# A change to a kernel

A Trainium2 kernel in Tile for eight cores. Each change is traced through the code before it is run; then its result is given, and at the end why.

## The inputs

From the reference program:

~~~python
kernel_name = 'mk_decoder_postln_d1_seqx_r8_56c187'
~~~

The reference program's inputs, by name, type and shape, before any split over the cores:

~~~text
x: bfloat16 [16, 128, 128]
ctx_1024: bfloat16 [16, 128, 128]
L0_attn_W_Q: bfloat16 [16, 64, 128]
L0_attn_b_Q: bfloat16 [16, 64]
L0_attn_W_K: bfloat16 [16, 64, 128]
L0_attn_b_K: bfloat16 [16, 64]
L0_attn_W_V: bfloat16 [16, 64, 128]
L0_attn_b_V: bfloat16 [16, 64]
L0_attn_W_O: bfloat16 [16, 128, 64]
L0_attn_b_O: bfloat16 [128]
L0_xattn_Wq: bfloat16 [1024, 128]
L0_xattn_bq: bfloat16 [1024]
L0_xattn_Wk: bfloat16 [1024, 128]
L0_xattn_bk: bfloat16 [1024]
L0_xattn_Wv: bfloat16 [1024, 128]
L0_xattn_bv: bfloat16 [1024]
L0_xattn_Wo: bfloat16 [128, 1024]
L0_xattn_bo: bfloat16 [128]
L0_ffn_routing_token: bfloat16 [128]
L0_ffn_light_gamma: bfloat16 [128]
L0_ffn_light_w1: bfloat16 [128, 64]
L0_ffn_light_b1: bfloat16 [64]
L0_ffn_light_w2: bfloat16 [64, 128]
L0_ffn_light_b2: bfloat16 [128]
L0_ffn_heavy_gamma: bfloat16 [128]
L0_ffn_heavy_w1: bfloat16 [128, 512]
L0_ffn_heavy_b1: bfloat16 [512]
L0_ffn_heavy_w2: bfloat16 [512, 128]
L0_ffn_heavy_b2: bfloat16 [128]
~~~

## The kernel

This version passes the check below. Lines that stand in the diff are not repeated here, as marked.

~~~python
from concourse import mybir, bass
# ... lines 2 to 14 stand in the diff
def kernel(tc, ins, outs):
    nc = tc.nc
    V, S, G, PE = nc.vector, nc.scalar, nc.gpsimd, nc.tensor
    out = outs[0][:, :, :]
    ins = {k: v[tuple([slice(None)] * len(v.shape))] for k, v in ins.items()}
    with tc.sbuf_pool(name="sb", bufs=1) as sb, tc.psum_pool(name="ps", bufs=1) as ps:
        def big(name, dt=F32, shape=(128, 1024)):
            return ps.tile(list(shape), dt, name=name, tag="big", bufs=3)
        def small(name, dt=F32, shape=(128, 512)):
            return ps.tile(list(shape), dt, name=name, tag="sm", bufs=2)
        def cp(eng, o, i):
            if eng is S:
# ... lines 27 to 303 stand in the diff
            cc.remote_dma_broadcast_einops(every[:], y[:].rearrange("p b d -> p (b d)"), remote_sem=recv,
                                           repeat="R p f -> S p R f")
            cc.wait_inc(recv, 16, acquire=[every[:]])
        nc.sync.dma_start(out=out.rearrange("(r b) s d -> s (r b) d", r=8),
                          in_=every[:].rearrange("p r (b d) -> p (r b) d", d=128))
~~~

## The check

Each version is built for the chip and then run in the instruction-level simulator with its race detector on. The run must end, and the outputs must be finite and agree with the reference within bounds. A version can fail by a data race, a semaphore race, a deadlock, NaN or inf, wrong values, a read of memory that it has not written, or a refusal by the build. The simulator fills memory that was never written with NaN and refuses most reads of bytes that still belong to an earlier tile. Tile gives a tile its slot at its first write; tiles of one tag take their slots in the order in which the code first writes them, while other ready work may be reordered; a deadlock over slots is found when the kernel is built.

## Change 1, to the kernel above

~~~diff
--- before.py
+++ after.py
@@ -2,13 +2,15 @@
 from concourse.masks import make_identity
 BF = mybir.dt.bfloat16
 F32 = mybir.dt.float32
+I32 = mybir.dt.int32
 ACT = mybir.ActivationFunctionType
 ALU = mybir.AluOpType
 AX = mybir.AxisListType
 NB = 2
-T = 128
-D = 128
 BIG = 1.0e30
+SHIFT = 40.0
+LO, HI = 1.0e-30, 1.0e30
+CH = ((0, 1, 4, 5), (2, 3, 6, 7))
 def input_shard_spec():
     sh = (("core_a", "core_b", "hbm"), None, None)
     return {"x": sh, "ctx_1024": sh}
@@ -27,277 +29,365 @@
                 S.copy(o, i)
             else:
                 V.tensor_copy(o, i)
+        def tload(name, src, eng, shape=(128, 1024), part=None):
+            t = sb.tile(list(shape), BF, name=name)
+            eng.dma_start_transpose(out=t[:], in_=src)
+            return t
         def load(name, shape, src, eng):
             t = sb.tile(shape, BF, name=name)
             eng.dma_start(out=t[:], in_=src)
             return t
-        x_sb = load("x_sb", [128, NB, D], ins["x"].rearrange("b s d -> s b d"), nc.sync)
-        wn = {}
-        def load_w(key, src, eng):
-            wn[key] = load("wn_" + key, [128, 8, 128], src, eng)
-        load_w("q", ins["L0_attn_W_Q"].rearrange("(c i) k d -> (i k) c d", i=2), nc.scalar)
-        load_w("k", ins["L0_attn_W_K"].rearrange("(c i) k d -> (i k) c d", i=2), nc.sync)
-        load_w("v", ins["L0_attn_W_V"].rearrange("(c i) k d -> (i k) c d", i=2), nc.scalar)
-        ctx_sb = load("ctx_sb", [128, NB, D], ins["ctx_1024"].rearrange("b s d -> s b d"), nc.sync)
-        wo_n = load("wo_n", [128, 16, 64], ins["L0_attn_W_O"].rearrange("h d k -> d h k"), nc.sync)
-        load_w("xk", ins["L0_xattn_Wk"].rearrange("(c p) d -> p c d", p=128), nc.scalar)
-        load_w("xv", ins["L0_xattn_Wv"].rearrange("(c p) d -> p c d", p=128), nc.sync)
-        load_w("xq", ins["L0_xattn_Wq"].rearrange("(c p) d -> p c d", p=128), nc.scalar)
+        R = sb.tile([128, 128], BF, name="R")
+        V.memset(R[:], 0.0)
+        warm = sb.tile([128, 512], BF, name="warm")
+        V.memset(warm[:], 0.0)
+        xT = tload("xT", ins["x"].rearrange("b s d -> (b s) d"), nc.sync, (128, 256))
+        wqT = tload("wqT", ins["L0_attn_W_Q"].rearrange("h k d -> (h k) d"), nc.scalar)
+        wkT = tload("wkT", ins["L0_attn_W_K"].rearrange("h k d -> (h k) d"), nc.sync)
+        wvT = tload("wvT", ins["L0_attn_W_V"].rearrange("h k d -> (h k) d"), nc.scalar)
+        bqT = load("bqT", [128, 8], ins["L0_attn_b_Q"].rearrange("(c i) k -> (i k) c", i=2), nc.sync)
+        ctxT = tload("ctxT", ins["ctx_1024"].rearrange("b s d -> (b s) d"), nc.sync, (128, 256))
+        xkwT = tload("xkwT", ins["L0_xattn_Wk"], nc.sync)
+        xvwT = tload("xvwT", ins["L0_xattn_Wv"], nc.sync)
+        woT = sb.tile([128, 8, 128], BF, name="woT")
+        for i in range(2):
+            nc.sync.dma_start_transpose(out=woT[64 * i:64 * i + 64].rearrange("p c d -> p (c d)"),
+                                        in_=ins["L0_attn_W_O"][8 * i:8 * i + 8].rearrange("h d k -> (h d) k"))
+        xqwT = tload("xqwT", ins["L0_xattn_Wq"], nc.sync)
         xwo_n = load("xwo_n", [128, 1024], ins["L0_xattn_Wo"], nc.sync)
-        w1h = load("w1h", [128, 512], ins["L0_ffn_heavy_w1"], nc.scalar)
-        w1l = load("w1l", [128, 64], ins["L0_ffn_light_w1"], nc.scalar)
+        w1h = load("w1h", [128, 512], ins["L0_ffn_heavy_w1"], nc.sync)
         w2h = load("w2h", [128, 4, 128], ins["L0_ffn_heavy_w2"].rearrange("(c p) d -> p c d", p=128), nc.sync)
-        w2l = load("w2l", [64, 128], ins["L0_ffn_light_w2"], nc.sync)
-        def padded(name, cols):
-            t = sb.tile([128, cols], BF, name=name)
-            G.memset(t[:], 0.0)
-            return t
-        bq = padded("bq", 128)
-        bk = padded("bk", 128)
-        bv = padded("bv", 1024)
-        xbq = padded("xbq", 128)
-        xbk = padded("xbk", 128)
-        xbv = padded("xbv", 128)
-        b1h = padded("b1h", 128)
-        b1l = padded("b1l", 64)
-        fin = padded("fin", 4 * 128)
-        nc.sync.dma_start(out=bq[0:8, :], in_=ins["L0_attn_b_Q"].rearrange("(c i) k -> c (i k)", i=2))
-        nc.sync.dma_start(out=bk[0:8, :], in_=ins["L0_attn_b_K"].rearrange("(c i) k -> c (i k)", i=2))
-        nc.sync.dma_start(out=bv[0:1, :], in_=ins["L0_attn_b_V"].rearrange("h k -> (h k)").unsqueeze(0))
-        for t, nm in ((xbq, "L0_xattn_bq"), (xbk, "L0_xattn_bk"), (xbv, "L0_xattn_bv")):
-            for j in range(2):
-                nc.scalar.dma_start(out=t[0:16, 64 * j:64 * j + 64], in_=ins[nm].rearrange("(h k) -> h k", k=64))
-        nc.sync.dma_start(out=fin[0:1, 0:128], in_=ins["L0_attn_b_O"].unsqueeze(0))
-        nc.sync.dma_start(out=fin[0:1, 128:256], in_=ins["L0_xattn_bo"].unsqueeze(0))
-        nc.sync.dma_start(out=fin[0:1, 256:384], in_=ins["L0_ffn_light_b2"].unsqueeze(0))
-        nc.sync.dma_start(out=fin[0:1, 384:512], in_=ins["L0_ffn_heavy_b2"].unsqueeze(0))
-        nc.scalar.dma_start(out=b1h[0:4, :], in_=ins["L0_ffn_heavy_b1"].rearrange("(c p) -> c p", p=128))
-        nc.scalar.dma_start(out=b1l[0:1, :], in_=ins["L0_ffn_light_b1"].unsqueeze(0))
-        gam = sb.tile([128, 2], BF, name="gam")
-        nc.sync.dma_start(out=gam[:, 0:1], in_=ins["L0_ffn_light_gamma"].unsqueeze(1))
-        nc.sync.dma_start(out=gam[:, 1:2], in_=ins["L0_ffn_heavy_gamma"].unsqueeze(1))
+        r_bq, r_xbk, r_xbv, r_xbq, r_bv, r_b1, r_fin, r_gam = 0, 0, 16, 32, 40, 48, 53, 57
+        def row(r0, n, src, c0=0, c1=128):
+            G.dma_start(out=R[r0:r0 + n, c0:c1], in_=src)
+        for i in range(2):
+            row(r_xbk, 16, ins["L0_xattn_bk"].rearrange("(h k) -> h k", k=64), 64 * i, 64 * i + 64)
+        for i in range(2):
+            row(r_xbv, 16, ins["L0_xattn_bv"].rearrange("(h k) -> h k", k=64), 64 * i, 64 * i + 64)
+        for i in range(2):
+            row(r_bv, 8, ins["L0_attn_b_V"][8 * i:8 * i + 8], 64 * i, 64 * i + 64)
+        row(r_fin + 0, 1, ins["L0_attn_b_O"].unsqueeze(0))
+        row(r_xbq, 8, ins["L0_xattn_bq"].rearrange("(h k) -> h k", k=128))
+        row(r_fin + 1, 1, ins["L0_xattn_bo"].unsqueeze(0))
+        row(r_gam + 0, 1, ins["L0_ffn_heavy_gamma"].unsqueeze(0))
+        row(r_gam + 1, 1, ins["L0_ffn_light_gamma"].unsqueeze(0))
+        row(r_b1, 4, ins["L0_ffn_heavy_b1"].rearrange("(c p) -> c p", p=128))
+        row(r_b1 + 4, 1, ins["L0_ffn_light_b1"].unsqueeze(0), 0, 64)
+        row(r_fin + 2, 1, ins["L0_ffn_heavy_b2"].unsqueeze(0))
+        row(r_fin + 3, 1, ins["L0_ffn_light_b2"].unsqueeze(0))
+        w1l = sb.tile([128, 128], BF, name="w1l")
+        w2l = sb.tile([128, 128], BF, name="w2l")
         ident = sb.tile([128, 128], BF, name="ident")
         make_identity(nc, ident[:])
-        ones = sb.tile([128, 128], BF, name="ones")
+        G.memset(w1l[:], 0.0)
+        G.memset(w2l[:], 0.0)
+        G.dma_start(out=w1l[:, 0:64], in_=ins["L0_ffn_light_w1"])
+        G.dma_start(out=w2l[0:64, :], in_=ins["L0_ffn_light_w2"])
+        nshift = sb.tile([128, 1], F32, name="nshift")
+        V.memset(nshift[:], -SHIFT)
+        mhalf = sb.tile([128, 2], F32, name="mhalf")
+        G.memset(mhalf[:], -0.5)
+        ones = sb.tile([128, 2], F32, name="ones")
         G.memset(ones[:], 1.0)
-        one0 = sb.tile([128, 128], BF, name="one0")
-        G.memset(one0[:], 0.0)
-        G.memset(one0[0:1, :], 1.0)
-        ind = sb.tile([128, 16, 128], BF, name="ind")
-        G.memset(ind[:], 0.0)
-        G.affine_select(out=ind[:], in_=ind[:], compare_op=ALU.not_equal, fill=1.0, base=0,
-                        pattern=[[-1, 16], [0, 128]], channel_multiplier=1)
-        ml = sb.tile([128, 16, 8], BF, name="ml")
-        G.memset(ml[:], 0.0)
-        G.affine_select(out=ml[:], in_=ml[:], compare_op=ALU.not_equal, fill=1.0, base=0,
-                        pattern=[[0, 16], [-1, 8]], channel_multiplier=1)
-        mr = sb.tile([128, 64, 8], BF, name="mr")
-        G.memset(mr[:], -BIG)
-        G.affine_select(out=mr[:], in_=mr[:], compare_op=ALU.not_equal, fill=0.0, base=0,
-                        pattern=[[0, 64], [-1, 8]], channel_multiplier=1)
-        def transpose8(name, src, eng):
-            p = small(name + "_p", BF, (128, 1024))
-            o = sb.tile([128, 1024], BF, name=name)
-            for c in range(8):
-                PE.transpose(p[:, c * 128:(c + 1) * 128], src(c), ident[:])
-            cp(eng, o[:], p[:])
-            return o
-        def transpose2(name, src, eng):
-            p = small(name + "_p", BF, (128, 256))
-            o = sb.tile([128, 256], BF, name=name)
-            for b in range(NB):
-                PE.transpose(p[:, b * 128:(b + 1) * 128], src(b), ident[:])
-            cp(eng, o[:], p[:])
-            return o
-        xT = transpose2("xT", lambda b: x_sb[:, b, :], V)
-        wqT = transpose8("wqT", lambda c: wn["q"][:, c, :], V)
-        wkT = transpose8("wkT", lambda c: wn["k"][:, c, :], V)
-        wvT = transpose8("wvT", lambda c: wn["v"][:, c, :], V)
-        def proj_self(name, wT, bias, engs):
-            o = sb.tile([128, 8, 256], BF, name=name)
-            for g in range(2):
-                p = big(name + "_p")
-                for j in range(2):
-                    pj = p[:, j * 512:(j + 1) * 512]
-                    c0 = g * 4 + j * 2
-                    PE.matmul(pj, bias[:], ind[:, c0:c0 + 2, :].unsqueeze(2).to_broadcast([128, 2, 2, 128]),
-                              start=True, stop=True, skip_group_check=True)
-                    for c in range(2):
-                        PE.matmul(p[:, j * 512 + c * 256:j * 512 + (c + 1) * 256],
-                                  wT[:, (c0 + c) * 128:(c0 + c + 1) * 128], xT[:],
-                                  start=False, stop=True, skip_group_check=True)
-                cp(engs[g], o[:, g * 4:(g + 1) * 4, :].rearrange("p c t -> p (c t)"), p[:])
-            return o
-        qT = proj_self("qT", wqT, bq, (V, S))
-        kT = proj_self("kT", wkT, bk, (V, S))
-        v_sb = sb.tile([128, NB, 1024], BF, name="v_sb")
-        for b in range(NB):
+        v_sb = sb.tile([128, NB, 16, 66], BF, name="v_sb")
+        xv = sb.tile([128, NB, 16, 66], BF, name="xv")
+        G.memset(v_sb[:, :, :, 64:66], 1.0)
+        G.memset(xv[:, :, :, 64:66], 1.0)
+        scr = sb.tile([128, 2], F32, name="scr")
+        S.activation(scr[:, 0:1], nshift[:], ACT.Exp)
+        mr8 = sb.tile([128, 8], BF, name="mr8")
+        V.tensor_scalar(mr8[:], ident[:, 0:8], 1.0, BIG, op0=ALU.subtract, op1=ALU.mult)
+        mlt = sb.tile([128, 16, 8], BF, name="mlt")
+        V.tensor_copy(mlt[:], ident[:, 0:8].unsqueeze(1).to_broadcast([128, 16, 8]))
+        ml = mlt[:].rearrange("p g s -> p (g s)")
+        mr = mr8[:].unsqueeze(1).to_broadcast([128, 64, 8])
+        rc_all = sb.tile([128, 64], F32, name="rc_all")
+        def warmup(n):
+            p = small("warm_p")
+            for _ in range(n):
+                PE.matmul(p[:], warm[:, 0:128], warm[:], start=True, stop=True)
+        def mm(o, l, r, start=False):
+            PE.matmul(o, l, r, start=start, stop=True, skip_group_check=True)
+        def rowsel(r):
+            return ident[:, r:r + 1].to_broadcast([128, 128])
+        warmup(6)
+        qT = sb.tile([128, 8, 256], BF, name="qT")
+        kT = sb.tile([128, 8, 256], BF, name="kT")
+        def proj_qk(wT, o, g, name):
+            p = big(name)
+            for j, c in enumerate(CH[g]):
+                mm(p[:, j * 256:(j + 1) * 256], wT[:, c * 128:(c + 1) * 128], xT[:], start=(j % 2 == 0))
+            dst = o[:].rearrange("p (x g y) t -> p g x y t", x=2, g=2)[:, g]
+            src = p[:].rearrange("p (x y t) -> p x y t", x=2, y=2)
+            if o is qT:
+                bias = bqT[:].rearrange("p (x g y) -> p g x y", x=2, g=2)[:, g]
+                for x in range(2):
+                    V.tensor_tensor(dst[:, x], src[:, x], bias[:, x].unsqueeze(2).to_broadcast([128, 2, 256]), op=ALU.add)
+            else:
+                for x in range(2):
+                    S.copy(dst[:, x], src[:, x])
+        def proj_v(b, eng):
             p = big("v_p")
             for j in range(2):
-                PE.matmul(p[:, j * 512:(j + 1) * 512], one0[:], bv[:, j * 512:(j + 1) * 512], start=True, stop=False)
-                PE.matmul(p[:, j * 512:(j + 1) * 512], xT[:, b * 128:(b + 1) * 128], wvT[:, j * 512:(j + 1) * 512],
-                          start=False, stop=True)
-            cp((V, S)[b], v_sb[:, b, :], p[:])
-        def attn(name, b, kop, qop, vop, masked):
-            nm = sb.tile([128, 128], BF, name=name + "_nm", tag="nm", bufs=2)
-            G.memset(nm[:], 0.0)
-            for half in range(2):
-                p = big(name + "_s")
-                for u in range(2):
-                    pu = p[:, u * 512:(u + 1) * 512]
-                    if masked:
-                        PE.matmul(pu, ml[:].rearrange("k g s -> k (g s)"), mr[:].rearrange("k g s -> k (g s)"),
-                                  start=True, stop=True, skip_group_check=True)
-                    for w in range(4):
-                        h = 2 * (half * 4 + w) + u
-                        PE.matmul(pu[:, w * 128:(w + 1) * 128], qop(h), kop(h), start=not masked, stop=True,
-                                  skip_group_check=True)
-                V.tensor_reduce(out=nm[:, half * 8:half * 8 + 8], in_=p[:].rearrange("p (a t) -> p a t", t=128),
-                                axis=AX.X, op=ALU.max, negate=True)
-            mp = small(name + "_mp", BF, (128, 128))
-            PE.transpose(mp[:], nm[:], ident[:])
-            mT = sb.tile([128, 128], BF, name=name + "_mT", tag="mT", bufs=2)
-            cp(V, mT[:], mp[:])
-            pT = sb.tile([128, 2, 2, 512], BF, name=name + "_pT", tag="pT", bufs=2)
-            for half in range(2):
-                p = big(name + "_sT")
-                for u in range(2):
-                    pu = p[:, u * 512:(u + 1) * 512]
-                    if masked:
-                        PE.matmul(pu, ml[:].rearrange("k g s -> k (g s)"), mr[:].rearrange("k g s -> k (g s)"),
-                                  start=True, stop=True, skip_group_check=True)
-                    for w in range(4):
-                        h = 2 * (half * 4 + w) + u
-                        r = half * 8 + u * 4 + w
-                        pw = pu[:, w * 128:(w + 1) * 128]
-                        PE.matmul(pw, kop(h), qop(h), start=not masked, stop=True, skip_group_check=True)
-                        PE.matmul(pw, ident[:, r:r + 1].to_broadcast([128, 128]), mT[:], start=False, stop=True,
-                                  skip_group_check=True)
-                S.activation(pT[:, half].rearrange("p u t -> p (u t)"), p[:], ACT.Exp, scale=0.125)
-            oT = sb.tile([128, 8, 128], BF, name=name + "_oT", tag="oT", bufs=2)
-            for half in range(2):
-                p = big(name + "_o")
+                mm(p[:, j * 512:(j + 1) * 512], xT[:, b * 128:(b + 1) * 128], wvT[:, j * 512:(j + 1) * 512], start=True)
+            cp(eng, v_sb[:, b, :, 0:64], p[:].rearrange("p (h k) -> p h k", k=64))
+        def head(g, u, w):
+            return 2 * CH[g][w] + u
+        def sa_scores(p, b, g, safe):
+            for w in range(4):
                 for u in range(2):
                     pr = slice(64 * u, 64 * u + 64)
-                    PE.matmul(p[pr, 512:1024], ones[:, 0:64], pT[:, half, u, :], start=True, stop=True,
-                              skip_group_check=True)
+                    c = CH[g][w]
+                    mm(p[:, u * 512 + w * 128:u * 512 + (w + 1) * 128],
+                       kT[pr, c, b * 128:(b + 1) * 128], qT[pr, c, b * 128:(b + 1) * 128], start=(w == 0))
+        def sa_max(b):
+            nm = sb.tile([128, 128], BF, name="nm", tag="nm", bufs=2)
+            V.memset(nm[:], 0.0)
+            for g in range(2):
+                p = big("sa_n")
+                for w in range(4):
+                    for u in range(2):
+                        pr = slice(64 * u, 64 * u + 64)
+                        c = CH[g][w]
+                        mm(p[:, u * 512 + w * 128:u * 512 + (w + 1) * 128],
+                           qT[pr, c, b * 128:(b + 1) * 128], kT[pr, c, b * 128:(b + 1) * 128], start=(w == 0))
+                V.tensor_reduce(out=nm[:, g * 8:g * 8 + 8], in_=p[:].rearrange("p (a t) -> p a t", t=128),
+                                axis=AX.X, op=ALU.max, negate=True)
+            return nm
+        def transposed(nm):
+            mp = small("mp", BF, (128, 128))
+            PE.transpose(mp[:], nm[:], ident[:])
+            mT = sb.tile([128, 128], BF, name="mT", tag="mT", bufs=2)
+            V.tensor_copy(mT[:], mp[:])
+            return mT
+        def expo(p, dst, safe):
+            if safe:
+                S.activation(dst, p, ACT.Exp, scale=0.125)
+            else:
+                S.activation(dst, p, ACT.Exp, scale=0.125, bias=nshift[:])
+        def stats(p, name):
+            st = sb.tile([128, 6], F32, name=name + "_st", tag="st", bufs=4)
+            V.bn_stats(st[:], p)
+            mv = sb.tile([128, 2], F32, name=name + "_mv", tag="mv", bufs=4)
+            V.bn_aggr(mv[:], st[:])
+            return mv
+        def rsqrt(vv, n):
+            G.tensor_tensor(vv[:, 0:n], vv[:, 0:n], mhalf[:, 0:n], op=ALU.pow)
+        def self_attn(b, safe, x1, prep=()):
+            mT = transposed(sa_max(b)) if safe else None
+            pT = sb.tile([128, 2, 2, 512], BF, name="sa_pT", tag="pT", bufs=2)
+            for g in range(2):
+                p = big("sa_s")
+                sa_scores(p, b, g, safe)
+                if safe:
+                    for r in range(8):
+                        mm(p[:, r * 128:(r + 1) * 128], rowsel(g * 8 + r), mT[:])
+                expo(p[:], pT[:, g].rearrange("p u t -> p (u t)"), safe)
+            o_n = sb.tile([128, 8, 2, 64], BF, name="sa_on", tag="on", bufs=2)
+            for fn in prep:
+                fn()
+            for g in range(2):
+                p = big("sa_o")
+                for u in range(2):
                     for w in range(4):
-                        h = 2 * (half * 4 + w) + u
-                        PE.matmul(p[pr, w * 128:(w + 1) * 128], vop(h), pT[:, half, u, w * 128:(w + 1) * 128],
-                                  start=True, stop=True, skip_group_check=True)
-                rc = sb.tile([128, 512], F32, name=name + "_rc", tag="rc", bufs=2)
-                V.reciprocal(rc[:], p[:, 512:1024])
-                V.tensor_tensor(oT[:, half * 4:half * 4 + 4, :].rearrange("p c t -> p (c t)"), p[:, 0:512], rc[:], op=ALU.mult)
+                        h = head(g, u, w)
+                        mm(p[:, u * 512 + w * 66:u * 512 + w * 66 + 65], pT[:, g, u, w * 128:(w + 1) * 128],
+                           v_sb[:, b, h, 0:65], start=(w == 0))
+                def dst(u):
+                    return o_n[:].rearrange("p (g y u) i k -> p g u i y k", g=2, u=2)[:, g, u]
+                normalise4(p, dst, rc_all[:, 16 * b + 8 * g:16 * b + 8 * g + 8])
+            yp = small("sa_y", F32, (128, 128))
+            mm(yp[:], xT[:, b * 128:(b + 1) * 128], ident[:], start=True)
+            mm(yp[:], rowsel(r_fin), R[:])
+            for c in range(8):
+                mm(yp[:], RT[:, r_bv + c:r_bv + c + 1].to_broadcast([128, 128]), woT[:, c, :])
+            oT = out_transpose(o_n)
+            for c in range(8):
+                mm(yp[:], oT[:, c, :], woT[:, c, :])
+            mv = stats(yp[:], "ln1")
+            vv = sb.tile([128, 2], F32, name="ln1_v", tag="vv", bufs=4)
+            V.tensor_scalar_add(vv[:, 0:1], mv[:, 1:2], 1e-5)
+            rsqrt(vv, 1)
+            V.tensor_scalar(x1[:, b, :], yp[:], mv[:, 0:1], vv[:, 0:1], op0=ALU.subtract, op1=ALU.mult)
+        def normalise4(p, dst, rc):
+            pv = p[:].rearrange("p (u f) -> p u f", u=2)[:, :, 0:264].rearrange("p u (w k) -> p u w k", k=66)
+            V.reciprocal(rc.rearrange("p (u w) -> p u w", u=2), pv[:, :, :, 64])
+            for u in range(2):
+                V.tensor_tensor(dst(u), pv[:, u, :, 0:64].rearrange("p (i y) k -> p i y k", i=2),
+                                rc[:, u * 4:u * 4 + 4].rearrange("p (i y) -> p i y", i=2).unsqueeze(3).to_broadcast([128, 2, 2, 64]),
+                                op=ALU.mult)
+        def out_transpose(o_n, eng=None):
+            oT = sb.tile([128, 8, 128], BF, name="oT", tag="oT", bufs=2)
+            p = small("oT_p", BF, (128, 1024))
+            on = o_n[:].rearrange("p c i k -> p c (i k)")
+            for c in range(8):
+                PE.transpose(p[:, c * 128:(c + 1) * 128], on[:, c], ident[:])
+            V.tensor_copy(oT[:].rearrange("p c q -> p (c q)"), p[:])
             return oT
-        eps = 1e-5
-        expo = sb.tile([128, 2], F32, name='expo')
-        G.memset(expo[:, 0:1], -0.5)
-        G.memset(expo[:, 1:2], 0.5)
-        def layernorm_stats(p, name):
-            st = sb.tile([128, 6], F32, name=name + "_st", tag="st", bufs=2)
-            V.bn_stats(st[:], p)
-            mv = sb.tile([128, 2], F32, name=name + "_mv", tag="mv", bufs=2)
-            V.bn_aggr(mv[:], st[:])
-            rs = sb.tile([128, 1], F32, name=name + "_rs", tag="rs", bufs=2)
-            G.tensor_scalar_add(rs[:], mv[:, 1:2], eps)
-            G.tensor_tensor(rs[:], rs[:], expo[:, 0:1], op=ALU.pow)
-            return mv, rs
-        def out_proj(name, oT, woT, res, brow):
-            p = small(name, F32, (128, 128))
-            PE.matmul(p[:], ident[:], res, start=True, stop=False)
-            for r in brow:
-                PE.matmul(p[:], one0[:], fin[:, r * 128:(r + 1) * 128], start=False, stop=False)
-            for c in range(8):
-                PE.matmul(p[:], oT[:, c, :], woT[:, c * 128:(c + 1) * 128], start=False, stop=(c == 7))
-            return p
-        woT = transpose8("woT", lambda c: wo_n[:, 2 * c:2 * c + 2, :].rearrange("p a k -> p (a k)"), V)
-        x1 = sb.tile([128, NB, 128], BF, name="x1")
-        for b in range(NB):
-            oT = attn("sa", b,
-                      lambda h: kT[64 * (h % 2):64 * (h % 2) + 64, h // 2, b * 128:(b + 1) * 128],
-                      lambda h: qT[64 * (h % 2):64 * (h % 2) + 64, h // 2, b * 128:(b + 1) * 128],
-                      lambda h: v_sb[:, b, h * 64:(h + 1) * 64], False)
-            p = out_proj("sa_y", oT, woT, x_sb[:, b, :], (0,))
-            mv, rs = layernorm_stats(p[:], "ln1")
-            V.tensor_scalar(x1[:, b, :], p[:], mv[:, 0:1], rs[:], op0=ALU.subtract, op1=ALU.mult)
-        ctxT = transpose2("ctxT", lambda b: ctx_sb[:, b, :], V)
-        xkT = transpose8("xkT", lambda c: wn["xk"][:, c, :], V)
-        xvT = transpose8("xvT", lambda c: wn["xv"][:, c, :], V)
-        xqT = transpose8("xqT", lambda c: wn["xq"][:, c, :], V)
-        xwoT = transpose8("xwoT", lambda c: xwo_n[:, c * 128:(c + 1) * 128], V)
-        def proj_x(name, wT, bias, srcT, engs):
-            o = sb.tile([128, 16, 16, 8], BF, name=name)
-            for g in range(2):
-                p = big(name + "_p")
-                for j in range(2):
-                    h0 = g * 8 + j * 4
-                    PE.matmul(p[:, j * 512:(j + 1) * 512], bias[:], ind[:, h0:h0 + 4, :].rearrange("k h t -> k (h t)"),
-                              start=True, stop=True, skip_group_check=True)
-                    for h in range(h0, h0 + 4):
-                        for b in range(NB):
-                            PE.matmul(p[64 * b:64 * b + 64, (h - g * 8) * 128:(h - g * 8 + 1) * 128],
-                                      wT[:, h * 64:(h + 1) * 64], srcT[:, b * 128:(b + 1) * 128],
-                                      start=False, stop=True, skip_group_check=True)
-                cp(engs[g], o[:, :, g * 8:(g + 1) * 8, :],
-                   p[:].rearrange("p (h s i) -> p i h s", h=8, s=8))
-            return o
-        xk = proj_x("xk_o", xkT, xbk, ctxT, (V, S))
-        xvt = proj_x("xv_o", xvT, xbv, ctxT, (V, S))
-        xv = sb.tile([128, 16, 128], BF, name="xv")
-        for g in range(2):
+        def proj_x(o, wT, r0, g, eng):
+            p = big("px")
+            for j in range(2):
+                h0 = g * 8 + j * 4
+                mm(p[:, j * 512:(j + 1) * 512], R[:],
+                   ident[:, r0 + h0:r0 + h0 + 4].unsqueeze(2).to_broadcast([128, 4, 128]), start=True)
+            for j in range(8):
+                for b in range(NB):
+                    mm(p[64 * b:64 * b + 64, j * 128:(j + 1) * 128], wT[:, (g * 8 + j) * 64:(g * 8 + j + 1) * 64],
+                       ctxT[:, b * 128:(b + 1) * 128])
+            cp(eng, o[:, :, g * 8:(g + 1) * 8, :], p[:].rearrange("p (h s i) -> p i h s", h=8, s=8))
+        xkA = sb.tile([128, 16, 16, 8], BF, name="xkA")
+        xkB = sb.tile([128, 16, 16, 8], BF, name="xkB")
+        xvt = sb.tile([128, 16, 16, 8], BF, name="xvt")
+        xwoT = sb.tile([128, 8, 128], BF, name="xwoT")
+        def xk_swap():
+            nc.sync.dma_start(out=xkB[0:64], in_=xkA[64:128])
+            nc.sync.dma_start(out=xkB[64:128], in_=xkA[0:64])
+        def xv_t(g):
             p = small("xv_p", BF, (128, 1024))
             for j in range(8):
                 PE.transpose(p[:, j * 128:(j + 1) * 128], xvt[:, g * 8 + j].rearrange("p h s -> p (h s)"), ident[:])
-            cp(V, xv[:, g * 8:(g + 1) * 8, :].rearrange("p i d -> p (i d)"), p[:])
-        x1T = transpose2("x1T", lambda b: x1[:, b, :], V)
-        xq = proj_x("xq_o", xqT, xbq, x1T, (V, S))
-        V.tensor_scalar_mul(w1h[:], w1h[:], gam[:, 1:2])
-        V.tensor_scalar_mul(w1l[:], w1l[:], gam[:, 0:1])
+            V.tensor_copy(xv[:, :, g * 8:(g + 1) * 8, 0:64].rearrange("p b i k -> p i b k"),
+                          p[:].rearrange("p (i b k) -> p i b k", i=8, b=2))
+        def xwo_t():
+            p = small("xwo_p", BF, (128, 1024))
+            for c in range(8):
+                PE.transpose(p[:, c * 128:(c + 1) * 128], xwo_n[:, c * 128:(c + 1) * 128], ident[:])
+            S.copy(xwoT[:].rearrange("p c d -> p (c d)"), p[:])
+        def xkop(b, hh, si):
+            t = xkA if hh == b else xkB
+            return t[64 * hh:64 * hh + 64, si].rearrange("p h s -> p (h s)")
+        def cross_attn(b, safe, x1, x2, xn):
+            tp = small("x1T_p", BF, (128, 128))
+            PE.transpose(tp[:], x1[:, b, :], ident[:])
+            x1T = sb.tile([128, 128], BF, name="x1T", tag="x1T", bufs=2)
+            V.tensor_copy(x1T[:], tp[:])
+            xq = sb.tile([128, 16, 8, 8], BF, name="xq", tag="xq", bufs=2)
+            p = big("xq_p")
+            for j in range(2):
+                mm(p[:, j * 512:(j + 1) * 512], R[:],
+                   ident[:, r_xbq + 4 * j:r_xbq + 4 * j + 4].unsqueeze(2).to_broadcast([128, 4, 128]), start=True)
+            for h in range(8):
+                mm(p[:, h * 128:(h + 1) * 128], xqwT[:, h * 128:(h + 1) * 128], x1T[:])
+            for j in range(2):
+                cp((V, S)[j], xq[:, :, 4 * j:4 * j + 4, :], p[:, j * 512:(j + 1) * 512].rearrange("p (h s i) -> p i h s", h=4, s=8))
+            def xqop(hh, si):
+                return xq[64 * hh:64 * hh + 64, si].rearrange("p h s -> p (h s)")
+            mT = None
+            if safe:
+                nm = sb.tile([128, 128], BF, name="xnm", tag="nm", bufs=2)
+                V.memset(nm[:], 0.0)
+                for q4 in range(4):
+                    pp = big("xa_n")
+                    for hh in range(2):
+                        mm(pp[:, hh * 512:(hh + 1) * 512], ml, mr, start=True)
+                        for w in range(4):
+                            mm(pp[64 * hh:64 * hh + 64, hh * 512 + w * 128:hh * 512 + (w + 1) * 128],
+                               xqop(hh, q4 * 4 + w), xkop(b, hh, q4 * 4 + w))
+                    for hh in range(2):
+                        pr = slice(64 * hh, 64 * hh + 64)
+                        V.tensor_reduce(out=nm[pr, q4 * 4:q4 * 4 + 4],
+                                        in_=pp[pr, hh * 512:(hh + 1) * 512].rearrange("p (a t) -> p a t", t=128),
+                                        axis=AX.X, op=ALU.max, negate=True)
+                mT = transposed(nm)
+            pT = sb.tile([128, 2, 8, 8, 2, 8], BF, name="xa_pT", tag="pT", bufs=2)
+            for g in range(2):
+                p = big("xa_s")
+                for hh in range(2):
+                    mm(p[:, hh * 512:(hh + 1) * 512], ml, mr, start=True)
+                for w in range(8):
+                    for hh in range(2):
+                        mm(p[:, hh * 512 + w * 64:hh * 512 + (w + 1) * 64], xkop(b, hh, g * 8 + w), xqop(hh, g * 8 + w))
+                if safe:
+                    for w in range(8):
+                        for hh in range(2):
+                            mm(p[:, hh * 512 + w * 64:hh * 512 + (w + 1) * 64], rowsel(g * 8 + w), mT[:, 64 * hh:64 * hh + 64])
+                expo(p[:].rearrange("p (u x s) -> p u x s", u=2, s=8), pT[:, g].rearrange("p i h u s -> p u (i h) s"), safe)
+            o_n = sb.tile([128, 8, 2, 64], BF, name="xa_on", tag="on", bufs=2)
+            for g in range(2):
+                p = big("xa_o")
+                for w in range(8):
+                    mm(p[:, (w // 4) * 512 + (w % 4) * 66:(w // 4) * 512 + (w % 4) * 66 + 65],
+                       pT[:, g, w].rearrange("p h u s -> p (h u s)"), xv[:, b, g * 8 + w, 0:65], start=(w % 4 == 0))
+                def dst(u):
+                    return o_n[:].rearrange("p (g u i) y k -> p g u i y k", g=2, u=2)[:, g, u]
+                normalise4(p, dst, rc_all[:, 32 + 16 * b + 8 * g:32 + 16 * b + 8 * g + 8])
+            yp = small("xa_y", F32, (128, 128))
+            mm(yp[:], ident[:], x1[:, b, :], start=True)
+            mm(yp[:], rowsel(r_fin + 1), R[:])
+            oT = out_transpose(o_n)
+            for c in range(8):
+                mm(yp[:], oT[:, c, :], xwoT[:, c, :])
+            mv = stats(yp[:], "ln2")
+            vv = sb.tile([128, 2], F32, name="ln2_v", tag="vv", bufs=4)
+            V.tensor_scalar_add(vv[:, 0:1], mv[:, 1:2], 1e-5)
+            V.tensor_scalar(vv[:, 1:2], vv[:, 0:1], 1e-24 / 128.0, mv[:, 1:2], op0=ALU.mult, op1=ALU.max)
+            rsqrt(vv, 2)
+            V.tensor_scalar(xn[:, b, :], yp[:], mv[:, 0:1], vv[:, 1:2], op0=ALU.subtract, op1=ALU.mult)
+            V.tensor_scalar(x2[:, b, :], yp[:], mv[:, 0:1], vv[:, 0:1], op0=ALU.subtract, op1=ALU.mult)
+        def ffn(b, x2, xn, y):
+            tp = small("xnT_p", BF, (128, 128))
+            PE.transpose(tp[:], xn[:, b, :], ident[:])
+            xnT = sb.tile([128, 128], BF, name="xnT", tag="xnT", bufs=2)
+            V.tensor_copy(xnT[:], tp[:])
+            p = big("ff_h", F32, (128, 1024))
+            mm(p[:, 0:512], R[:], ident[:, r_b1:r_b1 + 4].unsqueeze(2).to_broadcast([128, 4, 128]), start=True)
+            mm(p[:, 512:640], R[:], ident[:, r_b1 + 4:r_b1 + 5].to_broadcast([128, 128]), start=True)
+            for c in range(4):
+                mm(p[:, c * 128:(c + 1) * 128], w1h[:, c * 128:(c + 1) * 128], xnT[:])
+            mm(p[:, 512:640], w1l[:], xnT[:])
+            hh = sb.tile([128, 5, 128], BF, name="hh", tag="hh", bufs=2)
+            S.activation(hh[:].rearrange("p c t -> p (c t)"), p[:, 0:640], ACT.Gelu)
+            yp = small("ff_y", F32, (128, 128))
+            mm(yp[:], ident[:], x2[:, b, :], start=True)
+            for r in (2, 3):
+                mm(yp[:], rowsel(r_fin + r), R[:])
+            for c in range(4):
+                mm(yp[:], hh[:, c, :], w2h[:, c, :])
+            mm(yp[:], hh[:, 4, :], w2l[:])
+            mv = stats(yp[:], "ln3")
+            vv = sb.tile([128, 2], F32, name="ln3_v", tag="vv", bufs=4)
+            V.tensor_scalar_add(vv[:, 0:1], mv[:, 1:2], 1e-5)
+            rsqrt(vv, 1)
+            V.tensor_scalar(y[:, b, :], yp[:], mv[:, 0:1], vv[:, 0:1], op0=ALU.subtract, op1=ALU.mult)
+        x1 = sb.tile([128, NB, 128], BF, name="x1")
         x2 = sb.tile([128, NB, 128], BF, name="x2")
         xn = sb.tile([128, NB, 128], BF, name="xn")
+        y = sb.tile([128, NB, 128], BF, name="y")
+        for g in range(2):
+            proj_qk(wqT, qT, g, "q_p")
+            proj_qk(wkT, kT, g, "k_p")
+        RTp = small("RT_p", BF, (128, 128))
+        RT = sb.tile([128, 128], BF, name="RT")
+        def rt():
+            PE.transpose(RTp[:], R[:], ident[:])
+            V.tensor_copy(RT[:], RTp[:])
+        self_attn(0, False, x1, prep=(lambda: proj_v(0, V), lambda: proj_v(1, V), rt))
+        self_attn(1, False, x1, prep=(lambda: proj_x(xkA, xkwT, r_xbk, 0, S), lambda: proj_x(xkA, xkwT, r_xbk, 1, S), xk_swap,
+                                      lambda: proj_x(xvt, xvwT, r_xbv, 0, S), lambda: proj_x(xvt, xvwT, r_xbv, 1, S),
+                                      lambda: xv_t(0), lambda: xv_t(1), xwo_t))
+        gam = sb.tile([128, 2], F32, name="gam")
+        V.tensor_copy(gam[:], RT[:, r_gam:r_gam + 2])
+        G.tensor_scalar_mul(w1h[:], w1h[:], gam[:, 0:1])
+        G.tensor_scalar_mul(w1l[:], w1l[:], gam[:, 1:2])
         for b in range(NB):
-            pr = slice(64 * b, 64 * b + 64)
-            oT = attn("xa", b,
-                      lambda i: xk[pr, i].rearrange("p h s -> p (h s)"),
-                      lambda i: xq[pr, i].rearrange("p h s -> p (h s)"),
-                      lambda i: xv[:, i, 64 * b:64 * b + 64], True)
-            p = out_proj("xa_y", oT, xwoT, x1[:, b, :], (1,))
-            mv, rs = layernorm_stats(p[:], "ln2")
-            V.tensor_scalar(x2[:, b, :], p[:], mv[:, 0:1], rs[:], op0=ALU.subtract, op1=ALU.mult)
-            f = sb.tile([128, 4], F32, name="rmsf", tag="rmsf", bufs=2)
-            G.tensor_scalar_mul(f[:, 0:1], mv[:, 1:2], 128.0)
-            G.tensor_tensor(f[:, 0:1], f[:, 0:1], expo[:, 1:2], op=ALU.pow)
-            V.tensor_scalar(f[:, 1:2], f[:, 0:1], rs[:], 1e-12, op0=ALU.mult, op1=ALU.max)
-            V.reciprocal(f[:, 2:3], f[:, 1:2])
-            V.tensor_scalar(f[:, 3:4], f[:, 2:3], rs[:], 128.0 ** 0.5, op0=ALU.mult, op1=ALU.mult)
-            V.tensor_scalar(xn[:, b, :], p[:], mv[:, 0:1], f[:, 3:4], op0=ALU.subtract, op1=ALU.mult)
-        xnT = transpose2("xnT", lambda b: xn[:, b, :], V)
-        ph = big("ph")
-        hh = sb.tile([128, 4, 256], BF, name="hh")
-        for j in range(2):
-            PE.matmul(ph[:, j * 512:(j + 1) * 512], b1h[:],
-                      ind[:, 2 * j:2 * j + 2, :].unsqueeze(2).to_broadcast([128, 2, 2, 128]), start=True, stop=True, skip_group_check=True)
-            for c in range(2):
-                cc = 2 * j + c
-                PE.matmul(ph[:, cc * 256:(cc + 1) * 256], w1h[:, cc * 128:(cc + 1) * 128], xnT[:],
-                          start=False, stop=True, skip_group_check=True)
-        S.activation(hh[:].rearrange("p c t -> p (c t)"), ph[:], ACT.Gelu)
-        pl = small("pl", F32, (64, 256))
-        hl = sb.tile([64, 256], BF, name="hl")
-        PE.matmul(pl[:], b1l[:], ind[:, 0:1, :].to_broadcast([128, 2, 128]), start=True, stop=False)
-        PE.matmul(pl[:], w1l[:], xnT[:], start=False, stop=True)
-        S.activation(hl[:], pl[:], ACT.Gelu)
-        y = sb.tile([128, NB, 128], BF, name="y")
+            cross_attn(b, False, x1, x2, xn)
+        cl = sb.tile([128, 64], F32, name="cl")
+        V.tensor_scalar(cl[:], rc_all[:], LO, HI, op0=ALU.max, op1=ALU.min)
+        V.tensor_tensor(cl[:], cl[:], rc_all[:], op=ALU.not_equal)
+        flp = small("flp", F32, (1, 64))
+        PE.matmul(flp[:], ones[:, 0:1], cl[:], start=True, stop=True)
+        fl = sb.tile([1, 1], I32, name="fl")
+        V.tensor_reduce(out=fl[:], in_=flp[:], axis=AX.X, op=ALU.add)
         for b in range(NB):
-            p = small("ff_y", F32, (128, 128))
-            PE.matmul(p[:], ident[:], x2[:, b, :], start=True, stop=False)
-            for r in (2, 3):
-                PE.matmul(p[:], one0[:], fin[:, r * 128:(r + 1) * 128], start=False, stop=False)
-            for c in range(4):
-                PE.matmul(p[:], hh[:, c, b * 128:(b + 1) * 128], w2h[:, c, :], start=False, stop=False)
-            PE.matmul(p[:], hl[:, b * 128:(b + 1) * 128], w2l[:], start=False, stop=True)
-            mv, rs = layernorm_stats(p[:], "ln3")
-            V.tensor_scalar(y[:, b, :], p[:], mv[:, 0:1], rs[:], op0=ALU.subtract, op1=ALU.mult)
+            ffn(b, x2, xn, y)
+        bad = nc.values_load(fl[0:1, 0:1], min_val=0, max_val=128 * 64)
+        with tc.If(bad > 0):
+            for b in range(NB):
+                self_attn(b, True, x1)
+            for b in range(NB):
+                cross_attn(b, True, x1, x2, xn)
+            for b in range(NB):
+                ffn(b, x2, xn, y)
         every = sb.tile([128, 8, 256], BF, name="every")
         with tc.collective(replica_groups=[list(range(8))], shared_outs=[every[:]], sems=1) as cc:
             (recv,) = cc.sems
~~~

### Trace

1. Hunks in diff order.
 - Header: adds `I32`, `SHIFT`, `LO, HI`, `CH`; drops `T`, `D`.
 - Loads: transposing DMAs `xT`, `wqT`, `wkT`, `wvT`, `ctxT`, `xkwT`, `xvwT`, `xqwT`, `woT`; one row table `R`; `bqT`; padded `w1l`, `w2l`.
 - Constants: `ident`, `mhalf`, `nshift`, `ml`, `mr`, a ones column in `v_sb` and `xv`.
 - Self attention: fixed shift for the row maximum, sums in column 64, prep closures.
 - Cross attention: `xkA`/`xkB`, per-batch `xq`.
 - LayerNorms and FFN per batch.
 - Tail: flag `fl`, `values_load`, and `tc.If` with a safe recomputation.

2. PSUM space. "big" is 1024 fp32 = 4 KiB = 2 banks, times 3 = 6. "sm" is at most 2 KiB, times 2 = 2. The total is 8 of 8. Every bf16 (128, 1024) transpose tile is one bank.

3. Can two slots of "sm" deadlock? `self_attn` writes `yp` first, then `oT_p` inside `out_transpose`; `oT_p` frees after `V.tensor_copy(oT[:]...)`, and `yp` after its last LayerNorm read. Two are live at most. `RTp` is created early but first written in `rt()`, during prep of batch 0 and before `yp`. `warm_p` has no reader and ends with its matmuls. The `xv_t` and `xwo_t` tiles come one after another. No cycle appears; "big" tiles are each evacuated before later tiles need a third slot back.

4. Row table. Rows: xbk 0–15, xbv 16–31, xbq 32–39, bv 40–47, b1 48–52, fin 53–56, gam 57–58. They are disjoint, and `V.memset(R[:], 0.0)` covers the rest, so the K=128 matmuls over `R[:]` read no unwritten bytes. `rowsel(r)` gives out[m,n] = R[r,n]. For light b1 only columns 0:64 are filled; columns 64:128 stay zero, `w1l` and `w2l` are zero-padded, and Gelu(0)=0 adds nothing.

5. Is the head order consistent? `woT` partitions 64i+k, chunk c hold W_O[8i+c]. For g=0, `CH` gives c=0,1,4,5, hence heads u, 2+u, 8+u, 10+u. `dst` splits the eight chunks as (g y u), so head = 8i+4g+2y+u: w=0..3 gives u, 2+u, 8+u, 10+u. For g=1, w=3: 2·7+u = 14+u, and 8+4+2+u = 14+u. `bv` rows use the same 8i+c order. The order agrees.

6. `proj_qk`: chunk j goes to columns 256j with start on j=0 and j=2, one per bank. In `dst`, c = 4x+2g+y; for g=1, j=3, c=7. `bqT` has partition (i k) and column c, matching. The K bias is omitted: it adds q·bk, equal for all keys of one query, so softmax is unchanged. The V bias is added after normalisation by `mm(yp[:], RT[:, r_bv + c...], woT[:, c, :])`, which is valid because the weights sum to one. `RT` is written in batch 0's prep, before that read.

7. Accumulation bits. In `sa_o`, `start=(w == 0)` clears bank u; w=1..3 write columns 66, 132, 198 onward, find bits clear, and overwrite. The Trainium skill's PSUM page allows exactly this: first_mm only on the first matmul in the bank, with disjoint columns. Column 65 of each group is unwritten, but `pv` reads only 64 and 0:64. The same closes `xa_o`, with w=4 starting the second bank, and the scores.

8. Do different row tiles share a bank? Scores from partitions 64u go to `p[:, u * 512 + ...]`, so row tile 0 uses bank 0 and row tile 1 uses bank 1. Cross attention uses hh the same way. The two-row-tile collision does not arise.

9. Cross attention. `xkA` has batch b at partitions 64b. `xkop` needs batch b at 64hh; b=1, hh=0 takes `xkB[0:64]`, written from `xkA[64:128]`. `xq` has head 2h+hh at partition 64hh. `pT` is laid out i,h,u,s, so `(h u s)` lists queries by head 2h+u, as the o_n partitions need. `expo` reads u·512+w·64+h·8+s, and (i h) merges because 128 = 8·16. The mask product is mr8[s_m, s_n]: 0 on equal s, else -1e30; rows k≥8 have zero in `ml`.

10. Range. At scores near zero, exp(-40) is about 4e-18, the sum about 5e-16, its reciprocal about 2e15, inside `LO, HI`; bf16 keeps the exponent. Large scores whose sum stays finite but passes 1e30 give rc below `LO` and a set flag. The safe branch then adds -max: `nm` column g·8+u·4+w matches `rowsel(g * 8 + r)` over r=u·4+w. Results are rewritten through y before `every`.

11. LayerNorm merge. The old factor equals 1/max(sqrt(var), 1e-12·sqrt(var+eps)/sqrt(128)); squared, it is max(var, (var+eps)·1e-24/128), as written. The pow stays on GpSimd with SBUF operands. `w1h` takes gamma column 0 (heavy, row 57) and `w1l` column 1; the scaling lies outside the branch, so it happens once.

12. Operand legality. Transposing DMAs run on SP and ACT, into SBUF, on 2-byte data. Streams on two queues corrupt each other unless serialised (DMA page of the Trainium skill); no manual semaphores exist here and Tile serialises such transposes. The W_O source is only 64 wide: the same page says a free dim below 128 can fall back to a rearranged pattern. That costs about 65536/16 = 4096 descriptors per engine, under 65,535. `bqT` has a strided last dim: 1024 two-byte elements, slow but well formed. GpSimd touches no PSUM.

13. Flag. `cl` is 0 or 1; the fp32 matmul gives (1, 64). `tensor_reduce` adds into int32, at most 128·64 = 8192, exact in fp32. Could the builder refuse int32 accumulation? The output is 4 bytes wide; the Trainium skill does not say, so a little risk remains. `fl` is written before `values_load`, and Tile orders that read. Tiles first written inside the If reuse rotating tags with no holder outside needed within.

14. Weighing. No data fault is found; indices, bits, slots and biases close. The riskiest new access is the packed 66-column accumulation, closed by `start=(w == 0)`. What remains is builder acceptance of the 64-wide transpose, the int32 reduce and the conditional block. The forecast is a pass.

Verdict before the run: it passes the check (chance of passing: 74 in 100).

### Result

The version was refused by the build.

~~~text
ValueError: Not accumulating in float32! This might be a precision bug. Fix or silence `with nc.allow_low_precision(reason=...):`
~~~

## Trying a fix

Step 13 asked whether the builder would refuse int32 accumulation and left it open; the message, "Not accumulating in float32!", answers yes. It fits `V.tensor_reduce(out=fl[:], ..., op=ALU.add)`, whose output is `I32`. The sum needs a float32 tile, copied afterwards to `fl`; other printed `tensor_reduce` calls take a max.

~~~diff
--- before.py
+++ after.py
@@ -378,5 +378,7 @@
         PE.matmul(flp[:], ones[:, 0:1], cl[:], start=True, stop=True)
         fl = sb.tile([1, 1], I32, name="fl")
-        V.tensor_reduce(out=fl[:], in_=flp[:], axis=AX.X, op=ALU.add)
+        flf = sb.tile([1, 1], F32, name="flf")
+        V.tensor_reduce(out=flf[:], in_=flp[:], axis=AX.X, op=ALU.add)
+        V.tensor_copy(fl[:], flf[:])
         for b in range(NB):
             ffn(b, x2, xn, y)
~~~

The sum now lands in float32 and is a whole number of at most 8192, so the copy into `fl` is exact and `values_load` still reads int32. The new tile adds four bytes per partition and no PSUM. The refusal came before the load, the `tc.If` body and the simulation, so a fault there may have been hidden; indices, biases and banks look sound, which favours a pass. Chance of passing: 72 in 100.

The patched version passed the check.

The run confirms that the build accepts the sum once it goes to `flf` in float32, and that the outputs pass; it does not show whether the `tc.If` arm was taken, and the patched version was not run on a chip. The patch cures the fault and silences nothing; it gives up no part of the change and costs one extra copy. "adds four bytes per partition" is the data alone: the allocation is padded to 32.

## Why change 1 failed

The deciding rule comes from the message: the builder wants such a sum declared in float32, or `nc.allow_low_precision(reason=...)` around it. It looks at the declared type, not the range. The VectorE page of the Trainium skill gives 2^24 as the limit of exact integers, so the value was never in danger. Before the change the printed code held no add reduction, which is what had kept this rule from applying.

On a chip. The build refuses this version, so no program exists and nothing reaches a chip.

The trace in hindsight. Step 13 went wrong. It picked the right line and asked the right question, "Could the builder refuse int32 accumulation?", then weighed it by "The output is 4 bytes wide" and by exactness; the criterion is whether the type is float32. `I32` on `fl` together with `op=ALU.add` was visible before the run, but the rule that refuses the pair is taken here from the message. Step 14 listed "the int32 reduce" as residual risk and still forecast a pass.

Step 2 counts well. Step 12's "about 65536/16 = 4096" is for one of the two DMAs of `woT`, of 8 x 128 x 64 = 65536 elements each; it assumes one descriptor per element and all 16 engines, which no printed line fixes. The patched version keeps all other traced lines, the 64-wide transpose and `tc.If` among them.

To carry over. When a change adds an add reduction, read the dtype of its output tile: this builder refuses int32 even where the sum is small and exact, so reduce into float32 and convert with a separate copy, or, as the message offers, wrap the sum in `nc.allow_low_precision(reason=...)`, which was not tried here.
